# A change to a kernel

A Trainium2 kernel in raw Bass. Each change is traced through the code before it is run; then its result is given, and at the end why.

## The inputs

From the reference program:

~~~python
kernel_name = 'mk_macaron_d1_jaxref_r8_7b8864'
_drawn_inputs = setup_inputs
def setup_inputs(seed: int=0):
    np.random.seed(seed)
    _w = jnp.asarray
    def _L0_attn_setup():
        import jax, jax.numpy as jnp
        import numpy as np
        B, S, E, H, G = (2, 256, 256, 16, 4)
        D = E // H
        key = jax.random.key(seed)
        ks = jax.random.split(key, 7)
        scale = 1.0 / np.sqrt(E)
        x = jax.random.normal(ks[0], (B, S, E), dtype=jnp.float32)
        Wq = jax.random.normal(ks[1], (H, E, D), dtype=jnp.float32) * scale
        bq = jax.random.normal(ks[2], (H, D), dtype=jnp.float32) * 0.02
        Wk = jax.random.normal(ks[3], (G, E, D), dtype=jnp.float32) * scale
        bk = jax.random.normal(ks[4], (G, D), dtype=jnp.float32) * 0.02
        Wv = jax.random.normal(ks[5], (G, E, D), dtype=jnp.float32) * scale
        bv = jax.random.normal(ks[6], (G, D), dtype=jnp.float32) * 0.02
        return {'x': x, 'Wq': Wq, 'bq': bq, 'Wk': Wk, 'bk': bk, 'Wv': Wv, 'bv': bv}
    _L0_attn_in = _L0_attn_setup()
    def _L0_ffn_setup():
        import jax, jax.numpy as jnp
        import numpy as np
        H, I, E = (256, 512, 8)
        B, S = (2, 256)
        key = jax.random.key(seed)
        ks = jax.random.split(key, 5)
        scale = 0.02
        return {'hidden_states': jax.random.normal(ks[0], (B, S, H), dtype=jnp.float32), 'router_w': jax.random.normal(ks[1], (H, E), dtype=jnp.float32) * scale, 'gate_w': jax.random.normal(ks[2], (E, H, I), dtype=jnp.float32) * scale, 'up_w': jax.random.normal(ks[3], (E, H, I), dtype=jnp.float32) * scale, 'down_w': jax.random.normal(ks[4], (E, I, H), dtype=jnp.float32) * scale}
    _L0_ffn_in = _L0_ffn_setup()
    _d = {'L0_attn_x': _L0_attn_in['x'], 'L0_attn_Wq': _L0_attn_in['Wq'], 'L0_attn_bq': _L0_attn_in['bq'], 'L0_attn_Wk': _L0_attn_in['Wk'], 'L0_attn_bk': _L0_attn_in['bk'], 'L0_attn_Wv': _L0_attn_in['Wv'], 'L0_attn_bv': _L0_attn_in['bv'], 'L0_ffn_router_w': _L0_ffn_in['router_w'], 'L0_ffn_gate_w': _L0_ffn_in['gate_w'], 'L0_ffn_up_w': _L0_ffn_in['up_w'], 'L0_ffn_down_w': _L0_ffn_in['down_w']}
    _x0 = _d['L0_attn_x']
    _d['L0_attn_x'] = jax.random.normal(jax.random.fold_in(jax.random.key(seed), 1), (8, 256, 256), dtype=_x0.dtype)
    del _x0
    return _d
def setup_inputs(seed=0):
    import zlib
    import numpy as np
    out = dict(_drawn_inputs(seed))
    spreads = {}
    factors = {'L0_attn_bq': 8.0,
     'L0_attn_bk': 8.0,
     'L0_ffn_router_w': 4.376,
     'L0_ffn_gate_w': 4.08,
     'L0_ffn_up_w': 4.045,
     'L0_ffn_down_w': 4.043}
    for name, (base, spread) in spreads.items():
        noise = np.random.default_rng([zlib.crc32(name.encode()), seed]).standard_normal(out[name].shape)
        drawn = base * np.exp(spread * noise) if base else spread * noise
        out[name] = jnp.asarray(drawn.astype(out[name].dtype))
    for name, factor in factors.items():
        out[name] = (out[name] * factor).astype(out[name].dtype)
    return out
~~~

## The kernel

This version passes the check below. Parts that the changes do not touch are left out, as marked.

~~~python
from contextlib import ExitStack
import concourse.bass as bass
import numpy as np
from concourse import mybir
F32 = mybir.dt.float32
BF16 = mybir.dt.bfloat16
I32 = mybir.dt.int32
ALU = mybir.AluOpType
ACT = mybir.ActivationFunctionType
AX = mybir.AxisListType
P = 128
B, S, H = 8, 256, 256
T = B * S
NT = T // P
C = H // P
TB = S // P
NE, I = 8, 512
# ... lines 18 to 21 left out
SUB = 32
# ... lines 23 to 28 left out
NH, NG, D = 16, 4, 16
HG = NH // NG
# ... lines 31 to 33 left out
NEG = -1e30
Q_PART = (0, 0, 0, 2, 1, 1)
K_PART = (2, 1, 0, 0, 0, 1)
KROWS = len(Q_PART) * D
# ... lines 38 to 43 left out
XG, OB, QB, VB = NE, 4, 3, 4
FIRST_B = (5, 6)
FIRST = 5
STAGE = 8
EARLY_STEPS = 3
# ... lines 49 to 54 stand in the diff
CONST_N = sum(CONST.values())
CONSTB = {"identb": P, "before": P, "ones": P, "iota": P, "toks": NT * 2, "mask": HG * P}
CONSTB_AT = dict(zip(CONSTB, np.cumsum([0] + list(CONSTB.values())[:-1]).tolist()))
CONSTB_N = sum(CONSTB.values())
def split_partitions(a, n):
    (row, p), *cols = a.ap
    return bass.AP(a.tensor, a.offset, [[row * (p // n), n], [row, p // n], [1, int(np.prod([c for _, c in cols]))]])
# ... lines 62 to 67 left out
def constants():
    p = np.arange(P)
    f = np.zeros((P, CONST_N), np.float32)
    b = np.zeros((P, CONSTB_N), np.float32)
    def put(a, at, name, v):
        v = np.asarray(v, np.float32).reshape(-1, np.asarray(v).shape[-1])
        a[:, at[name]:at[name] + v.shape[1]] = v
    put(f, CONST_AT, "ident", np.eye(P))
    put(f, CONST_AT, "desc", NE - np.arange(NE)[None])
    put(f, CONST_AT, "lower", (np.arange(NE)[None, :] < np.arange(NE)[:, None]).reshape(1, -1))
    put(f, CONST_AT, "srow", np.arange(NSB)[None])
    put(f, CONST_AT, "base", P * np.arange(NE)[None])
    put(f, CONST_AT, "end", P * (np.arange(NE)[None] + 1))
    put(f, CONST_AT, "over", P * (NE - 1 - np.arange(NE)[None]))
    put(f, CONST_AT, "prow", p[:, None])
    put(f, CONST_AT, "parity", p[:, None] // D % 2 == np.arange(2)[None])
    toks = np.zeros((P, NT, 2))
    toks[:, :, 0] = P * np.arange(NT)[None] - PAD
    toks[:, :, 1] = p[:, None]
    put(b, CONSTB_AT, "toks", toks.reshape(P, -1))
    put(b, CONSTB_AT, "identb", np.eye(P))
# ... lines 89 to 95 stand in the diff
    with ExitStack() as ctx:
        def sb(name, shape, dt=F32):
            return ctx.enter_context(nc.sbuf_tensor(name, shape, dt))
# ... lines 99 to 102 left out
        rows = dram("rows", (T, H))
        x2d = dram("x2d", (T, H))
# ... lines 105 to 109 left out
        wq_s = sb("wq_s", [P, C, NH * D])
        wkv_s = sb("wkv_s", [P, C, 2 * NG * D])
        bq_s = sb("bq_s", [P, 5])
        bk_s = sb("bk_s", [NG * D, 1])
        bv_s = sb("bv_s", [P, NG * D])
# ... lines 115 to 155 left out
        tf = sb("tf", [P, NSB])
        sidx = sb("sidx", [P, NS], I32)
        gidx = sb("gidx", [P, NS], I32)
# ... lines 159 to 165 stand in the diff
        for name, d in shapes:
            n = int(np.prod(d))
            names = "abc"[:len(d)]
            views[name] = area[:, at_:at_ + n].rearrange(f"p ({' '.join(names)}) -> p {' '.join(names)}",
                                                         **dict(zip(names, d)))
            at_ += n
# ... lines 172 to 178 stand in the diff
            n = int(np.prod(shape))
            names = "abc"[:len(shape)]
            v = area[:, at:at + n]
# ... lines 182 to 184 left out
            return v, at + n
        xT, used = part(0, 2, C, P)
        xs, used = part(used, 2, H)
        sil, used = part(used, 2, I)
        hT, used = part(used, 2, IC, P)
        ob, used = part(used, OB, H)
        xg, used = part((QB - 1) * NH * S // 2, XG, H)
        k32 = sb("k32", [NG * D, S])
# ... lines 193 to 209 stand in the diff
        rc = sb("rc", [P, TB, HG])
        at = sb("at", [P, TB, HG * D])
        bank = [ctx.enter_context(nc.psum_tensor(f"bank{i}", [P, 512], F32)) for i in range(8)]
        bankm = bank[6][:, 0:P].bitcast(BF16)
        def cst(name):
            return cf[:, CONST_AT[name]:CONST_AT[name] + CONST[name]]
        def cstb(name):
            return cb[:, CONSTB_AT[name]:CONSTB_AT[name] + CONSTB[name]]
        ident, identb = cst("ident"), cstb("identb")
# ... lines 219 to 229 left out
        s_one = sem("s_one")
# ... lines 231 to 236 left out
        s_xs = [sem(f"s_xs{k}") for k in range(3)]
# ... lines 238 to 273 left out
        a_q0 = sem("a_q0")
        a_q32 = sem("a_q32")
        a_k32 = sem("a_k32")
        a_v = sem("a_v")
        a_vt = sem("a_vt")
        a_vp = sem("a_vp")
# ... lines 280 to 283 left out
        a_qs = [sem(f"a_qs{i}") for i in range(QB)]
        a_a = sem("a_a")
        a_am = sem("a_am")
        a_nm = sem("a_nm")
        a_mp = sem("a_mp")
        a_ms = sem("a_ms")
        a_mq = [sem(f"a_mq{i}") for i in range(QB)]
        a_st = sem("a_st")
        a_e = sem("a_e")
# ... lines 293 to 296 left out
        a_x3 = sem("a_x3")
# ... lines 298 to 304 left out
        def ln_sums(k, t, seen):
            if t % TB == 0:
                nc.vector.wait_ge(s_x[t // TB], 16 * (k + 1))
            nc.vector.bn_stats(bn[:, t, :], xt[:, t, :]).then_inc(dve, 1)
            seen[0] += 1
        def ln_stats(k, i, seen):
            t0, t1 = tiles(k, i)
            nc.vector.wait_ge(dve, seen[0])
            for t in range(t0, t1):
                nc.vector.bn_aggr(mv[:, t, :], bn[:, t, :]).then_inc(dve, 1)
            seen[0] += t1 - t0
            nc.vector.wait_ge(dve, seen[0])
            link(nc.vector.tensor_scalar(ve[:, t0:t1], mv[:, t0:t1, 1], EPS, None, ALU.add), seen)
            link(nc.vector.tensor_scalar(hv[:, t0:t1], ve[:, t0:t1].bitcast(I32), 1, None,
                                         ALU.arith_shift_right), seen)
            nc.vector.tensor_scalar(rs[:, t0:t1], hv[:, t0:t1], -1.0, RSQRT_MAGIC,
                                    ALU.mult, ALU.add).then_inc(s_st[k], 1)
# ... lines 322 to 332 left out
        def newton(v, r, n, done, seen, steps=range(3)):
            for step in steps:
# ... lines 335 to 338 left out
                if step < 2:
# ... lines 340 to 342 left out
        def newton_dve(v, r, n, done, seen, beside=()):
# ... lines 344 to 352 left out
            for step in range(3):
# ... lines 354 to 358 left out
                if step < 2:
                    then(last)
            last.then_inc(done, 1)
        def ln_newton(k, i, seen, eng=nc.gpsimd):
            t0, t1 = tiles(k, i)
            v, r, n = ve[:, t0:t1], rsf[:, t0:t1], nw[:, t0:t1]
            eng.wait_ge(s_st[k], i + 1)
            if eng is nc.gpsimd:
                newton(v, r, n, s_rs[k], seen)
                return
            beside = [lambda t=t: ln_sums(k, t, seen) for t in range(*tiles(k, i + 1))] if k == 1 and i == 0 else ()
            newton_dve(v, r, n, s_rs[k], seen, beside)
# ... lines 371 to 383 left out
        def round_stats_next(b, seen):
            nc.vector.wait_ge(s_x[b + 5], 32)
            for t in range(TB * (b + 5), TB * (b + 6)):
                mark(nc.vector.bn_stats(bn[:, t, :], xt[:, t, :]), seen)
        def round_stats_done(b, seen):
            nc.vector.wait_ge(a_x3, NG * B if b == FINAL else NG * b)
            for t in range(TB * (b - 1), NT if b == FINAL else TB * b):
                mark(nc.vector.bn_stats(bn[:, t, :], xt[:, t, :]), seen)
# ... lines 392 to 409 left out
        def round_newton(b, seen, *part):
            eng, steps = (nc.vector, newton_dve) if b == FINAL else (nc.gpsimd, newton)
            eng.wait_ge(s_st[2], b + 1)
            steps(of_round(ve[:], b), of_round(rsf, b), of_round(nw[:], b), s_rs[2], seen, *part)
# ... lines 414 to 419 left out
        def ln_apply(b, eng=nc.vector, which=range(TB)):
            done, n = (s_rs[1], 1 + (b >= 1) + (b >= 4)) if b < 5 else (s_rs[2], b - 4)
            eng.wait_ge(done, n)
            if b >= 2:
                eng.wait_ge(s_xp[1], b - 1)
                eng.wait_ge(s_xn, TB * b)
            for i in which:
                t = TB * b + i
                eng.tensor_scalar(xn[:, b % 2, i, :], xt[:, t, :], mv[:, t, 0:1], rsf[:, t:t + 1],
                                  ALU.subtract, ALU.mult).then_inc(s_xn, 1)
        def ln_transpose(k, b, ps):
            if k == 0:
                nc.tensor.wait_ge(s_x[b], 16)
            elif k == 1:
                nc.tensor.wait_ge(s_xn, TB * (b + 1))
            else:
                nc.tensor.wait_ge(a_x3, NG * (b + 1))
            src = xn[:, b % 2] if k == 1 else xt[:, TB * b:TB * b + TB]
            o = ps[:].rearrange("p (c s) -> p c s", c=C)
            for i in range(TB):
                for c in range(C):
                    last = nc.tensor.transpose(o[:, c, i * P:(i + 1) * P],
                                               src[:, i, c * P:(c + 1) * P], ident)
            last.then_inc(s_xp[k], 1)
        def ln_evacuate(k, b, ps):
            nc.scalar.wait_ge(s_xp[k], b + 1)
            dst = xnT[:, b % 2] if k < 2 else xnrT[:]
            nc.scalar.copy(dst, ps[:].rearrange("p (c s) -> p c s", c=C)).then_inc(s_xs[k], 1)
# ... lines 448 to 459 left out
        def logits_first(b):
            pe = nc.tensor
            pe.wait_ge(s_xs[0], b + 1)
# ... lines 463 to 471 left out
        def logits(b, ps):
            pe = nc.tensor
            pe.wait_ge(s_xs[2], b + 1)
# ... lines 475 to 506 left out
        def write_rows(eng, b):
            eng.wait_ge(a_x3, NG * (b + 1))
            eng.dma_start(rows[S * b:S * b + S, :].rearrange("(t p) f -> p t f", p=P),
                          xt[:, TB * b:TB * b + TB, :]).then_inc(s_rowa if b < BA else s_rowb, 16)
        def route_choice(l, phase, seen, parts=(0, 1, 2)):
# ... lines 512 to 517 left out
            if 0 in parts:
# ... lines 519 to 523 left out
                link(v.tensor_reduce(mxt, sgt, AX.X, ALU.max), seen)
            if 1 in parts:
                link(v.tensor_tensor(eqt, sgt, mxt.unsqueeze(2).to_broadcast([P, n, NE]), ALU.is_equal), seen)
                link(v.tensor_tensor(eqt, eqt, desc, ALU.mult), seen)
                link(v.tensor_reduce(pmt, eqt, AX.X, ALU.max), seen)
                v.tensor_tensor(oh[:, t0:t1], desc, pmt.unsqueeze(2).to_broadcast([P, n, NE]),
                                ALU.is_equal).then_inc(s_oh[l], 1)
            if 2 in parts:
                mark(v.tensor_copy(valst[:, :, 0:2], cstb("toks").rearrange("p (t k) -> p t k", k=2)[:, t0:t1]), seen)
# ... lines 533 to 659 left out
                nc.tensor.matmul(ps[:], identb, cstb("mask"), start=True, stop=True)
# ... lines 661 to 685 left out
        def rest_ranks_pe(l, ranks):
# ... lines 687 to 694 left out
            for t in range(TA, NT):
                last = pe.matmul(ranks[:, P + NE:P + 2 * NE], cstb("ones"), oh[:, t, :],
# ... lines 697 to 794 left out
        def ffn_gate_up(l, j, off):
# ... lines 796 to 800 left out
            for m, done in ((0, f_gp), (1, f_up)):
                ps = bank[2 * m + j % 2]
                for c in range(C):
                    w = (m * C + c) * I
                    if j == MIX:
                        for q in range(NQ):
                            last = pe.matmul(ps[SUB * q:SUB * q + SUB, :], xT[:, j % 2, c, SUB * q:SUB * q + SUB],
                                             stage[:, q, w:w + I], start=(c == 0), stop=(c == C - 1),
                                             tile_position=(0, SUB * q))
                    elif mixed(j):
# ... lines 811 to 819 left out
        def ffn_down(l, n, off):
# ... lines 821 to 827 left out
            for i in range(IC):
                at = 2 * C * I + i * H
                if n == MIX:
                    for q in range(NQ):
                        last = pe.matmul(bank[6][SUB * q:SUB * q + SUB, 0:H], hT[:, n % 2, i, SUB * q:SUB * q + SUB],
                                         stage[:, q, at:at + H], start=(i == 0), stop=(i == IC - 1),
                                         tile_position=(0, SUB * q))
                else:
                    last = pe.matmul(bank[6][:, 0:H], hT[:, n % 2, i, :],
                                     W[:, bass.ds(off + at, H)] if mixed(n) else W[:, off + at:off + at + H],
# ... lines 838 to 857 left out
        def ffn_pe(l):
            pe = nc.tensor
            offs = [(tile_of(j) % NE) * WE for j in range(NP)]
            for j in range(NP):
                if j == 0:
# ... lines 863 to 865 left out
                    else:
                        ln_transpose(2, B - 1, bank[4])
# ... lines 868 to 888 left out
        def ffn_act(l):
            a = nc.scalar
            def copy_tile(n):
# ... lines 892 to 894 left out
                a.copy(xT[:, n % 2], bank[5][:, 0:H].rearrange("p (c s) -> p c s", c=C)).then_inc(f_xs[l], 1)
# ... lines 896 to 917 left out
            for j in range(NP):
                if j == 0:
                    copy_tile(0)
                    if l == 1:
                        ln_evacuate(2, B - 1, bank[4])
# ... lines 923 to 940 left out
        def ffn_dve(l, seen):
            v = nc.vector
            def finish(n):
# ... lines 944 to 947 left out
                v.scalar_tensor_tensor(out=ob[:, n % OB, :], in0=bank[6][:, 0:H],
# ... lines 949 to 1004 left out
        def a_proj_q(b, ps=bank[7], halves=(0, 1)):
            pe = nc.tensor
            if 0 in halves:
                pe.wait_ge(s_xs[1], b + 1)
            for m in halves:
                for c in range(C):
                    last = pe.matmul(ps[:, m * S:(m + 1) * S], wq_s[:, c, m * P:(m + 1) * P],
                                     xnT[:, b % 2, c, :], start=(c == 0), stop=(c == C - 1))
            if 1 in halves:
                last.then_inc(a_q, 1)
        def a_proj_kv(b, ps=bank[6]):
            for c in range(C):
                last = nc.tensor.matmul(ps[:, 0:S], wkv_s[:, c, :], xnT[:, b % 2, c, :],
                                        start=(c == 0), stop=(c == C - 1))
            last.then_inc(a_kv, 1)
# ... lines 1020 to 1024 left out
        def a_proj_q0():
            for m in range(2):
                for c in range(C):
                    last = nc.tensor.matmul(PRO_Q0[:, m * S:(m + 1) * S], wq0_s[:, c, m * P:(m + 1) * P],
                                            xnT[:, 0, c, :], start=(c == 0), stop=(c == C - 1))
            last.then_inc(a_q0p, 1)
        def a_queries_first():
# ... lines 1032 to 1039 stand in the diff
            for o in range(2):
                v.tensor_scalar(k0[:, o, :], PRO_KR[:, 0:S], bq_s[:, 4:5], cst("parity")[:, o:o + 1],
                                ALU.add, ALU.mult).then_inc(a_k0, 1)
        def a_vt_act(b, ps=bank[6]):
            a = nc.scalar
            a.wait_ge(a_kv, b + 1)
            if b >= 1:
                a.wait_ge(a_vp, b)
            a.copy(vT[NG * D:P], ps[NG * D:P, 0:S]).then_inc(a_vt, 1)
        def a_vt_pe(b, ps=bank[6]):
            nc.tensor.wait_ge(a_vt, b + 1)
            nc.tensor.wait_ge(a_k32, b + 1)
            for i in range(TB):
                last = nc.tensor.transpose(ps[:, S + i * NG * D:S + (i + 1) * NG * D],
                                           vT[NG * D:P, i * P:(i + 1) * P], ident[NG * D:P, NG * D:P])
            last.then_inc(a_vp, 1)
        def a_split_act(b, ps=bank[7]):
            a = nc.scalar
            a.wait_ge(a_q, b + 1)
# ... lines 1059 to 1066 stand in the diff
            if b >= 2:
                a.wait_ge(a_qs[(b - 2) % QB], stacks_written(b - 2))
            a.wait_ge(a_q32, b + 1)
            a.copy(qp[:, b % 2, 0], q32[:]).then_inc(a_qh, 1)
            a.wait_ge(a_k32, b + 1)
            a.copy(kp[:, b % 2, 0], k32[:]).then_inc(a_qh, 1)
        def a_split_act3(b):
            a = nc.scalar
            a.wait_ge(a_qr, 2 * b + 1)
            a.copy(qp[:, b % 2, 1], qr[:]).then_inc(a_qm, 1)
            a.wait_ge(a_qr, 2 * b + 2)
            a.copy(kp[:, b % 2, 1], kr[:]).then_inc(a_qm, 1)
        def a_split_dve(b, ps=bank[6]):
            a_split_k(b, ps)
            a_split_v(b, ps)
        def a_split_k(b, ps=bank[6]):
# ... lines 1083 to 1086 left out
            v.tensor_scalar(k32[:], ps[0:NG * D, 0:S], bk_s[:], None, ALU.add).then_inc(a_k32, 1)
        def a_split_v(b, ps=bank[6]):
            v = nc.vector
            v.wait_ge(a_vp, b + 1)
            v.tensor_tensor(V[:, b % VB, :, :, 0:D],
                            ps[:, S:S + TB * NG * D].rearrange("p (t g d) -> p t g d", t=TB, g=NG),
                            bv_s[:].rearrange("p (g d) -> p g d", g=NG).unsqueeze(1).to_broadcast([P, TB, NG, D]),
                            ALU.add).then_inc(a_v, 1)
        def a_split_dve2(b, v=nc.vector):
# ... lines 1096 to 1098 left out
            v.tensor_tensor(qr[:], q32[:], qp[:, b % 2, 0], ALU.subtract).then_inc(a_qr, 1)
            v.wait_ge(a_qh, 2 * b + 2)
            v.tensor_tensor(kr[:], k32[:], kp[:, b % 2, 0], ALU.subtract).then_inc(a_qr, 1)
        def a_split_dve3(b, v=nc.vector):
            v.wait_ge(a_qm, 2 * b + 1)
            v.tensor_tensor(qp[:, b % 2, 2], qr[:], qp[:, b % 2, 1], ALU.subtract).then_inc(a_ql, 1)
            v.wait_ge(a_qm, 2 * b + 2)
            v.tensor_tensor(kp[:, b % 2, 2], kr[:], kp[:, b % 2, 1], ALU.subtract).then_inc(a_ql, 1)
        def a_stack(sp, b, parts=range(3)):
            r = b % QB
            if b >= QB and 0 in parts:
                sp.wait_ge(a_st, 3 * NG * (b - QB + 1))
# ... lines 1111 to 1119 stand in the diff
                for k in [k for k, q in enumerate(K_PART) if q == part]:
                    sp.dma_start(Ks[k * D:k * D + D, r].rearrange("d g s -> d (g s)"), third).then_inc(a_qs[r], 16)
        def stacks_written(b):
            return 16 * (len(Q_PART) + len(K_PART)) * (b // QB + 1)
# ... lines 1124 to 1130 stand in the diff
            pe = nc.tensor
            if k == 0:
                pe.wait_ge(a_q0, 2)
                pe.wait_ge(a_k0, 2)
# ... lines 1135 to 1159 stand in the diff
            b, g = divmod(m, NG)
            r = b % QB
            if g == 0 and u == 0:
                pe.wait_ge(a_qs[r], stacks_written(b))
            n = 3 * m + u
# ... lines 1165 to 1178 stand in the diff
                nc.vector.wait_ge(a_a, i + 1)
                a_max_of(0, *first_unit(i))
        def a_max_dve(m, u):
            b, g = divmod(m, NG)
            n = 3 * m + u
            nc.vector.wait_ge(a_a, n + 1)
# ... lines 1185 to 1197 stand in the diff
            if b >= 1:
                v.wait_ge(a_mp, b)
            v.tensor_scalar(nmx[:], mxa[:, b % 2], -1.0, None, ALU.mult).then_inc(a_nm, 1)
# ... lines 1201 to 1215 stand in the diff
            r = b % QB
            if n == 0 and u == 0:
                pe.wait_ge(a_qs[0], stacks_written(0))
            if g == 0 and u == 0:
# ... lines 1220 to 1234 stand in the diff
            if u == 0 and n >= 2:
                a.wait_ge(a_o, n - 1)
            a.activation(PT[:, n % 2, u * 512:(u + 1) * 512], bank[u][:], ACT.Exp,
# ... lines 1238 to 1246 stand in the diff
            pe = nc.tensor
            b, g = divmod(n, NG)
            pe.wait_ge(a_pm, 2 * n + 2)
            pe.wait_ge(a_v, b + 1)
# ... lines 1251 to 1259 stand in the diff
                                 tile_position=(0, 32 * h))
            last.then_inc(a_o, 1)
# ... lines 1262 to 1269 left out
        def a_heads_pe(n):
            pe = nc.tensor
            pe.wait_ge(a_os, n + 1)
            if n > LATE:
                pe.wait_ge(a_x3, n - 1)
            elif n == LATE:
                pe.wait_ge(a_am, 3 * NG * B)
            elif n >= 1:
                pe.wait_ge(a_x3, n)
# ... lines 1279 to 1281 left out
        def heads(n):
            return heads_bank(n)[:, 0:S].rearrange("p (t h d) -> p t h d", t=TB, h=HG)
        def a_heads_sum(n, seen):
            nc.vector.wait_ge(a_ot, n + 1)
            mark(nc.vector.reciprocal(rc[:], heads(n)[:, :, :, D]), seen)
        def a_heads_div(n, seen):
            nc.vector.wait_ge(dve, seen[0])
            mark(nc.vector.tensor_tensor(at[:].rearrange("p t (h d) -> p t h d", h=HG), heads(n)[:, :, :, 0:D],
                                         rc[:].unsqueeze(3).to_broadcast([P, TB, HG, D]), ALU.mult), seen)
        def a_heads_add(n, seen):
            b, g = divmod(n, NG)
# ... lines 1293 to 1299 stand in the diff
        PRO_Q0 = bank[4]
        def groups_at(n):
# ... lines 1302 to 1305 left out
        def _(sp):
            for b in range(B):
                sp.dma_start(xt[:, TB * b:TB * b + TB, :],
                             x[S * b:S * b + S, :].rearrange("(t p) f -> p t f", p=P)).then_inc(s_x[b], 16)
            def load_expert(e):
                n = WE // 3
                for m in range(3):
                    sp.dma_start(W[:, e * WE + m * n:e * WE + (m + 1) * n],
# ... lines 1314 to 1316 left out
            for e in range(EARLY, NE):
                sp.wait_ge(s_pace, e - EARLY + 1)
                load_expert(e)
            for dst, src in ((wq_s[:], wq.rearrange("(c p) e -> p c e", p=P)),
                             (wkv_s[:], wkv.rearrange("(c p) e -> p c e", p=P)),
                             (bq_s[:], bq), (bk_s[:], bk), (bv_s[:], bv)):
                sp.dma_start(dst, src).then_inc(s_aw, 16)
            for dst, src in ((wkr_s, wkr.rearrange("(c p) e -> p c e", p=P)),
                             (wq0_s[:], wq0.rearrange("(c p) e -> p c e", p=P))):
                sp.dma_start(dst, src).then_inc(s_aw, 16)
            sp.wait_ge(s_fin[0], 1)
            for b in range(B):
                sp.dma_start(xt[:, TB * b:TB * b + TB, :],
                             x2d[S * b:S * b + S, :].rearrange("(t p) f -> p t f", p=P)).then_inc(s_x[b], 16)
            sp.dma_start(Ks[KROWS:KROWS + 1].rearrange("o r g s -> o (r g s)"), onerow).then_inc(s_one, 16)
            a_stack(sp, 0)
            a_stack(sp, 1)
            a_stack(sp, 2)
            for b in range(B):
                if b + 1 < B:
                    a_max_row(sp, b + 1)
                if b + 3 < B:
                    a_stack(sp, b + 3)
        @block.gpsimd
        def _(p):
            seen = [0]
            nc.gpsimd.memset(V[:], 0.0).then_inc(s_const, 1)
            p.wait_ge(s_const, 1)
            nc.gpsimd.memset(V[:, :, :, :, D:D + 1], 1.0).then_inc(s_const, 1)
            p.wait_ge(s_const, 2)
            ffn_pool(0, seen)
# ... lines 1348 to 1359 stand in the diff
                b, g = divmod(n, NG)
                if g < TB and b + 4 < B:
                    ln_apply(b + 4, p, (g,))
# ... lines 1363 to 1374 left out
        def _(a):
# ... lines 1376 to 1378 left out
            for b in range(B):
                if b >= 2:
                    a.wait_ge(s_lp[0], b - 1)
                ln_evacuate(0, b, bank[6 + b % 2])
                if b == BA:
                    route_exp(0, 0)
# ... lines 1385 to 1402 stand in the diff
                more = n + 1 < NG * B
                prep = b + 3 < B
                if more:
                    a_exp(n + 1, 0)
                if prep and g == 1:
                    a_split_act2(b + 3)
                if prep and g == 2:
                    a_split_act3(b + 3)
# ... lines 1411 to 1413 left out
                if g == 2 and b >= 1:
                    ln_evacuate(2, b - 1, bank[6])
                    write_rows(a, b - 1)
                a_values_copy(n)
                if prep and g == 0:
                    a_split_act(b + 3)
                    a_vt_act(b + 3)
# ... lines 1421 to 1424 left out
                if g == 3 and b + 4 < B:
                    ln_evacuate(1, b + 4, bank[6])
# ... lines 1427 to 1429 left out
        def _(v):
            seen = [0]
            v.memset(R1[:, 0:4, :], 0.0).then_inc(s_zero, 1)
            v.memset(avg, 1.0 / H).then_inc(s_avg, 1)
# ... lines 1434 to 1437 left out
            ln_stats(0, 0, seen)
            ln_newton(0, 0, seen, v)
# ... lines 1440 to 1450 left out
            ln_stats(0, 1, seen)
            normalise(0, 0)
            ln_newton(0, 1, seen, v)
# ... lines 1454 to 1459 left out
            ln_stats(1, 0, seen)
            ln_newton(1, 0, seen, v)
            ln_apply(0)
            ln_stats(1, 1, seen)
# ... lines 1464 to 1484 stand in the diff
                *first, m = groups_at(n) or (NG * B,)
                more = m < NG * B
# ... lines 1487 to 1489 left out
                for e in first:
# ... lines 1491 to 1542 left out
        def _(pe):
# ... lines 1544 to 1547 left out
            for b in range(B):
                if b >= 2:
                    pe.wait_ge(s_xs[0], b - 1)
                ln_transpose(0, b, bank[6 + b % 2])
# ... lines 1552 to 1567 left out
            ln_transpose(1, 0, PRO_T[0])
            a_proj_q(0, PRO_Q[0])
            a_proj_kv(0, PRO_KV[0])
            a_proj_q0()
            a_vt_pe(0, PRO_KV[0])
            a_proj_kr()
# ... lines 1574 to 1586 stand in the diff
            pe.wait_ge(a_q32, 2)
            a_proj_q(2, PRO_Q[2], (0,))
            a_neg_pe(0)
# ... lines 1590 to 1611 stand in the diff
                if g == 1 and b + 3 < B:
                    a_vt_pe(b + 3)
                if g == 2 and b >= 1:
                    pe.wait_ge(a_ms, min(b + 2, B))
                    if b >= 2:
                        pe.wait_ge(s_ls, b - 1)
# ... lines 1618 to 1624 stand in the diff
                if g == 1:
                    if b >= 2:
                        pe.wait_ge(s_ls, b - 1)
# ... lines 1628 to 1639 stand in the diff
                    pe.wait_ge(s_ls, b - 1)
                    warm(5, bank[6])
# ... lines 1642 to 1645 left out
                if n >= 1:
                    pe.wait_ge(a_q32, min(b + 4, B))
                    a_heads_pe(n - 1)
                if g == 3 and b + 4 < B:
                    pe.wait_ge(a_ms, b + 2)
                    if b >= 1:
                        pe.wait_ge(s_ls, b)
                    ln_transpose(1, b + 4, bank[6])
# ... lines 1654 to 1656 left out
def kernel(**inputs):
    import concourse.bacc as bacc
    from concourse.bass_utils import run_bass_kernel_spmd
    a = {k: np.asarray(v) for k, v in inputs.items()}
    cf, cbf = constants()
    import ml_dtypes
    wq = a["L0_attn_Wq"].reshape(NH // 2, 2, H, D).transpose(2, 1, 3, 0).reshape(H, -1)
    bq = a["L0_attn_bq"].reshape(NH // 2, 2, D).transpose(1, 2, 0).reshape(2, P)
    wq0 = a["L0_attn_Wq"].reshape(NH // 2, 2, H, D).transpose(2, 1, 0, 3).reshape(H, -1)
    bq0 = a["L0_attn_bq"].reshape(NH // 2, 2, D).transpose(1, 0, 2).reshape(2, P)
    group = np.arange(P) // (2 * D)
    bkr = a["L0_attn_bk"].reshape(NG, D)[group, np.arange(P) % D]
    wkr = a["L0_attn_Wk"].reshape(NG, H, D)[group, :, np.arange(P) % D]
    arrays = {
        "x": a["L0_attn_x"].reshape(T, H),
        "wq": np.ascontiguousarray(wq),
        "bq": np.ascontiguousarray(np.concatenate([bq, bq0, bkr[None]]).T),
        "wkv": np.concatenate([a["L0_attn_Wk"].transpose(1, 2, 0).reshape(H, -1),
                               a["L0_attn_Wv"].transpose(1, 0, 2).reshape(H, -1)], 1),
        "wkr": np.ascontiguousarray(wkr.T),
        "wq0": np.ascontiguousarray(wq0),
        "bk": np.ascontiguousarray(a["L0_attn_bk"].T).reshape(NG * D, 1),
        "bv": np.ascontiguousarray(np.broadcast_to(a["L0_attn_bv"].reshape(1, -1), (P, NG * D))),
        "router": a["L0_ffn_router_w"],
        "wall": np.concatenate([a[n].reshape(NE, -1, P, a[n].shape[-1]).transpose(0, 2, 1, 3).reshape(NE * P, -1)
                                for n in ("L0_ffn_gate_w", "L0_ffn_up_w", "L0_ffn_down_w")], 1),
        "constf": cf, "constb": cbf.astype(ml_dtypes.bfloat16),
        "onerow": np.ones((1, QB * NG * S), ml_dtypes.bfloat16),
# ... lines 1685 to 1688 left out
    out = nc.dram_tensor("out", (T, H), F32, kind="ExternalOutput").ap()
    macaron(nc, *args, out)
    r = run_bass_kernel_spmd(nc, [arrays], core_ids=[0])
    return r.results[0]["out"].reshape(B, S, H)
~~~

## The check

Each version is built for the chip and then run in the instruction-level simulator with its race detector on. The run must end, and the outputs must be finite and agree with the reference within bounds. A version can fail by a data race, a semaphore race, a deadlock, NaN or inf, wrong values, a read of memory that it has not written, or a refusal by the build. The simulator fills memory that was never written with NaN and refuses most reads of bytes that still belong to an earlier tile.

## Change 1, to the kernel above

~~~diff
--- before.py
+++ after.py
@@ -49,6 +49,9 @@
 SIDE = (0, 2)
 FINAL = B - 1
 NQV = 4
+QW = 64
+NQB = S // QW
+BLOCKS = ((3, 0, 2 * P),), ((2, 0, 2 * P), (0, 3 * QW, 2 * P)), ((1, 0, P),)
 LATE = NH // 4 * B - 7
 CONST = {"ident": P, "desc": NE, "lower": NE * NE, "srow": NSB, "base": NE, "end": NE, "over": NE, "prow": 1, "parity": 2}
 CONST_AT = dict(zip(CONST, np.cumsum([0] + list(CONST.values())[:-1]).tolist()))
@@ -89,7 +92,8 @@
     put(b, CONSTB_AT, "before", p[:, None] < p[None, :])
     put(b, CONSTB_AT, "ones", np.ones((1, P)))
     put(b, CONSTB_AT, "iota", p[None, :])
-    put(b, CONSTB_AT, "mask", np.tile(np.where(p[None, :] > p[:, None], NEG, 0.0), (1, HG)))
+    half = np.arange(QW)
+    put(b, CONSTB_AT, "mask", np.tile(np.where(half[None, :] > half[:, None], NEG, 0.0), (P // QW, HG * P // QW)))
     return f, b
 def macaron(nc, x, wq, bq, wkv, wkr, wq0, bk, bv, router, wall, constf, constb, onerow,
             out):
@@ -159,7 +163,7 @@
         ms = sb("ms", [P, 3, NS])
         half = QB * NH * S // 2
         full = QB * (NH + NG) * S // 2
-        shapes = (("xt", (NT, H)), ("q32", (2, S)), ("qr", (2, S)), ("qp", (2, 3, S)), ("xn", (2, TB, H)),
+        shapes = (("xt", (NT, H)), ("q32", (NQB, 2, QW)), ("qr", (NQB, 2, QW)), ("qp", (2, 3, S)), ("xn", (2, TB, H)),
                   ("xnT", (2, C, S)), ("PT", (2, 3 * 512)))
         area = sb("area", [P, full + sum(int(np.prod(d)) for _, d in shapes)])
         views, at_ = {}, full
@@ -172,7 +176,7 @@
         xt, q32, qr, xn, xnT, PT = (views[name] for name in ("xt", "q32", "qr", "xn", "xnT", "PT"))
         PTf = PT.rearrange("p a b -> p (a b)")
         qp = views["qp"].rearrange("p a b c -> p (a b c)").bitcast(BF16).rearrange(
-            "p (r k m s) -> p r k m s", r=2, k=3, m=2)
+            "p (r k i m q) -> p r k i m q", r=2, k=3, i=NQB, m=2)
         stage = area[:, half:half + NQ * WE].rearrange("p (q n) -> p q n", q=NQ)
         avg = area[:, 0:P]
         def part(at, *shape):
@@ -193,17 +197,17 @@
         kr = sb("kr", [NG * D, S])
         vT = sb("vT", [P, S])
         kp = JV[0:NG * D, 0:2 * 3 * S].rearrange("p (r k s) -> p r k s", r=2, k=3)
-        Qs = area[:, 0:half].bitcast(BF16).rearrange("p (r h s) -> p r h s", r=QB, h=NH)
+        Qs = area[:, 0:half].bitcast(BF16).rearrange("p (r h i n) -> p r h i n", r=QB, h=NH // 2, i=NQB)
         Ks = area[:, half:full].bitcast(BF16).rearrange("p (r h s) -> p r h s", r=QB, h=NG)
         V = sb("V", [P, VB, TB, NG, 2 * D])
-        mxa = sb("mxa", [P, 2, TB, NH])
-        nmx = sb("nmx", [P, TB, NH], BF16)
-        mT = sb("mT", [NH, S], BF16)
+        mxa = sb("mxa", [P, 2, NH // 2, NQB])
+        nmx = sb("nmx", [P, NH // 2, NQB], BF16)
+        mT = sb("mT", [NH // 2 * NQB, P], BF16)
         fin = sb("fin", [1, 2])
         hh = PTf[:, 4 * I:6 * I].rearrange("p (r i) -> p r i", r=2)
         J1 = PTf[:, 0:NT * NV * NSB // 2].bitcast(BF16).rearrange("p (t k j) -> p t k j", t=NT, k=NV)
         wkr_s = xnrT[:].rearrange("p c s -> p (c s)")[:, 0:C * P].rearrange("p (c e) -> p c e", c=C)
-        q0 = PTf[:, 3 * 512:3 * 512 + 2 * S].rearrange("p (m s) -> p m s", m=2)
+        q0 = PTf[:, 3 * 512:3 * 512 + 2 * S].rearrange("p (i m q) -> p i m q", i=NQB, m=2)
         k0 = PTf[:, 4 * 512:4 * 512 + 2 * S].rearrange("p (o s) -> p o s", o=2)
         OT = sb("OT", [P, 2, S])
         wq0_s = OT
@@ -1032,8 +1036,8 @@
             a = nc.scalar
             a.wait_ge(a_q0p, 1)
             for m in range(2):
-                a.activation(q0[:, m, :], PRO_Q0[:, m * S:(m + 1) * S], ACT.Identity,
-                             bias=bq_s[:, 2 + m:3 + m]).then_inc(a_q0, 1)
+                a.activation(q0[:, :, m, :], PRO_Q0[:, m * S:(m + 1) * S].rearrange("p (i q) -> p i q", i=NQB),
+                             ACT.Identity, bias=bq_s[:, 2 + m:3 + m]).then_inc(a_q0, 1)
         def a_keys_first():
             v = nc.vector
             v.wait_ge(a_kr, 1)
@@ -1059,8 +1063,8 @@
             if b >= 1:
                 a.wait_ge(a_qr, 2 * b)
             for m in range(2):
-                last = a.activation(q32[:, m, :], ps[:, m * S:(m + 1) * S], ACT.Identity,
-                                    bias=bq_s[:, m:m + 1])
+                last = a.activation(q32[:, :, m, :], ps[:, m * S:(m + 1) * S].rearrange("p (i q) -> p i q", i=NQB),
+                                    ACT.Identity, bias=bq_s[:, m:m + 1])
             last.then_inc(a_q32, 1)
         def a_split_act2(b):
             a = nc.scalar
@@ -1111,9 +1115,9 @@
             for part in parts:
                 ready = (a_qh, a_qm, a_ql)[part]
                 sp.wait_ge(ready, 2 * b + 1)
-                third = qp[:, b % 2, part].rearrange("p m s -> p (m s)")
+                third = qp[:, b % 2, part].rearrange("p i m q -> p (i m q)")
                 for k in [k for k, q in enumerate(Q_PART) if q == part]:
-                    sp.dma_start(Qs[k * D:k * D + D, r].rearrange("d h s -> d (h s)"),
+                    sp.dma_start(Qs[k * D:k * D + D, r].rearrange("d h i n -> d (h i n)"),
                                  third).then_inc(a_qs[r], 16)
                 sp.wait_ge(ready, 2 * b + 2)
                 third = kp[:, b % 2, part]
@@ -1124,7 +1128,7 @@
         def a_max_row(sp, b):
             r = b % QB
             sp.wait_ge(a_ms, b + 1)
-            sp.dma_start(Qs[KROWS:KROWS + 1, r].rearrange("o h s -> o (h s)"), mT[:]).then_inc(a_mq[r], 16)
+            sp.dma_start(Qs[KROWS:KROWS + 1, r].rearrange("o h i n -> o (h i n)"), mT[:]).then_inc(a_mq[r], 16)
         def first_unit(i):
             return i // 6 * 2 + i % 2, i // 2 % 3, bank[(3, 4, 6, 7)[i % 4]]
         def a_first_max_pe(k):
@@ -1135,25 +1139,22 @@
             if k >= 2:
                 pe.wait_ge(a_am, 2 * (k - 1))
             pair = [first_unit(2 * k + i) for i in range(2)]
-            for h in range(HG):
-                for g, u, o in pair:
-                    rows32 = slice(2 * D * g, 2 * D * (g + 1))
-                    head = HG * g + h if u == 0 else HG * g + 2 * (u - 1) + h
-                    if u == 0:
-                        pe.matmul(o[:, h * P:(h + 1) * P], q0[rows32, head % 2, 0:P],
-                                  k0[rows32, head // 2 % 2, 0:P], start=(h == 0), stop=False,
-                                  tile_position=(2 * D * g, 0))
-                    elif h < 2:
-                        pe.matmul(o[:, h * S:(h + 1) * S], q0[rows32, head % 2, P:S],
-                                  k0[rows32, head // 2 % 2, :], start=(h == 0), stop=False,
-                                  tile_position=(2 * D * g, 0))
+            for h in range(2):
+                for i, at, step in BLOCKS[k % 3]:
+                    w = QW * (i + 1)
+                    for g, u, o in pair:
+                        rows32 = slice(2 * D * g, 2 * D * (g + 1))
+                        pe.matmul(o[:, h * step + at:h * step + at + w],
+                                  q0[rows32, i].rearrange("p m q -> p (m q)"), k0[rows32, h, 0:w],
+                                  start=(h == 0 and at == 0), stop=False, tile_position=(2 * D * g, 0))
             for g, u, o in pair:
                 a_max_mask(u, o).then_inc(a_a, 1)
         def a_max_mask(u, o):
-            if u == 0:
-                return nc.tensor.matmul(o[:], identb, cstb("mask"), start=False, stop=True)
-            return nc.tensor.matmul(o[:].rearrange("p (h k) -> p h k", h=2)[:, :, P:S], identb,
-                                    cstb("mask")[:, 0:2 * P].rearrange("p (h k) -> p h k", h=2),
+            diagonal = (slice(3 * QW, 4 * QW), slice(2 * QW, 4 * QW), slice(QW, 2 * QW))[u]
+            wide = (2 * P, 2 * P, P)[u]
+            n = diagonal.stop - diagonal.start
+            return nc.tensor.matmul(o[:, 0:2 * wide].rearrange("p (h k) -> p h k", h=2)[:, :, diagonal], identb,
+                                    cstb("mask")[:, 0:2 * n].rearrange("p (h k) -> p h k", h=2),
                                     start=False, stop=True)
         def a_max_pe(m, u):
             pe = nc.tensor
@@ -1165,14 +1166,11 @@
             if n >= 2:
                 pe.wait_ge(a_am, n - 1)
             o = bank[3 + n % 2]
-            if u == 0:
-                for h in range(HG):
-                    pe.matmul(o[:, h * P:(h + 1) * P], Qs[0:KROWS, r, HG * g + h, 0:P],
-                              Ks[0:KROWS, r, g, 0:P], start=(h == 0), stop=False)
-            else:
-                for h in range(2):
-                    pe.matmul(o[:, h * S:(h + 1) * S], Qs[0:KROWS, r, HG * g + 2 * (u - 1) + h, P:S],
-                              Ks[0:KROWS, r, g, :], start=(h == 0), stop=False)
+            for h in range(2):
+                for i, at, step in BLOCKS[u]:
+                    w = QW * (i + 1)
+                    pe.matmul(o[:, h * step + at:h * step + at + w], Qs[0:KROWS, r, 2 * g + h, i, :],
+                              Ks[0:KROWS, r, g, 0:w], start=(h == 0 and at == 0), stop=False)
             a_max_mask(u, o).then_inc(a_a, 1)
         def a_first_max_dve(k):
             for i in range(2 * k, 2 * k + 2):
@@ -1185,13 +1183,12 @@
             a_max_of(b, g, u, bank[3 + n % 2])
         def a_max_of(b, g, u, o):
             v = nc.vector
-            if u == 0:
-                v.tensor_reduce(mxa[:, b % 2, 0, HG * g:HG * g + HG],
-                                o[:].rearrange("p (h k) -> p h k", h=HG), AX.X, ALU.max).then_inc(a_am, 1)
-            else:
-                h0 = HG * g + 2 * (u - 1)
-                v.tensor_reduce(mxa[:, b % 2, 1, h0:h0 + 2],
-                                o[:].rearrange("p (h k) -> p h k", h=2), AX.X, ALU.max).then_inc(a_am, 1)
+            o = o[:, 0:(2 * S, 2 * S, S)[u]].rearrange("p (h k) -> p h k", h=2)
+            out = mxa[:, b % 2, 2 * g:2 * g + 2]
+            if u == 1:
+                v.tensor_reduce(out[:, :, 0], o[:, :, 3 * QW:4 * QW], AX.X, ALU.max)
+                o = o[:, :, 0:3 * QW]
+            v.tensor_reduce(out[:, :, (3, 2, 1)[u]], o, AX.X, ALU.max).then_inc(a_am, 1)
         def a_neg_dve(b):
             v = nc.vector
             v.wait_ge(a_am, 3 * NG * (b + 1))
@@ -1201,15 +1198,13 @@
         def a_neg_pe(b):
             pe = nc.tensor
             pe.wait_ge(a_nm, b + 1)
-            for i in range(TB):
-                last = pe.transpose(bankm[0:NH, i * P:(i + 1) * P], nmx[:, i, :], identb)
-            last.then_inc(a_mp, 1)
+            pe.transpose(bankm[0:NH // 2 * NQB, 0:P], nmx[:].rearrange("p h i -> p (h i)"), identb).then_inc(a_mp, 1)
         def a_neg_copy(b):
             v = nc.vector
             v.wait_ge(a_mp, b + 1)
             if b >= 1:
                 v.wait_ge(a_mq[(b - 1) % QB], 16 * ((b - 1) // QB + 1))
-            v.tensor_copy(mT[:], bankm[0:NH, 0:S]).then_inc(a_ms, 1)
+            v.tensor_copy(mT[:], bankm[0:NH // 2 * NQB, 0:P]).then_inc(a_ms, 1)
         def a_scores(n, u):
             pe = nc.tensor
             b, g = divmod(n, NG)
@@ -1220,15 +1215,13 @@
                 pe.wait_ge(a_mq[r], 16 * (b // QB + 1))
             if n >= 1:
                 pe.wait_ge(a_e, 3 * (n - 1) + u + 1)
-            if u < 2:
-                rhs = Qs[0:KROWS + 1, r, HG * g + 2 * u:HG * g + 2 * u + 2, :]
-                o = bank[u][:].rearrange("p (h q) -> p h q", h=2)
-                k0 = 0
-            else:
-                rhs = Qs[0:KROWS + 1, r, HG * g:HG * g + HG, P:S]
-                o = bank[u][:].rearrange("p (h q) -> p h q", h=HG)
-                k0 = P
-            pe.matmul(o, Ks[0:KROWS + 1, r, g, k0:k0 + P], rhs, start=True, stop=True).then_inc(a_st, 1)
+            i0, k0 = ((0, 0), (2, 0), (2, P))[u]
+            for h in range(2):
+                o = bank[u][:, h * S:(h + 1) * S].rearrange("p (m i q) -> p i m q", m=2, i=2)
+                last = pe.matmul(o, Ks[0:KROWS + 1, r, g, k0:k0 + P],
+                                 Qs[0:KROWS + 1, r, 2 * g + h, i0:i0 + 2].rearrange("p i (m q) -> p i m q", m=2),
+                                 start=True, stop=True)
+            last.then_inc(a_st, 1)
         def a_exp(n, u):
             a = nc.scalar
             a.wait_ge(a_st, 3 * n + u + 1)
@@ -1238,9 +1231,9 @@
                          scale=D ** -0.5).then_inc(a_e, 1)
         def a_mask(n):
             p = nc.gpsimd
-            for u, src in ((2, PT[:, n % 2, 0:1024].rearrange("p (h q) -> p h q", h=HG)[:, :, 0:P]),
-                           (3, PT[:, n % 2, 1024:1536].rearrange("p (h q) -> p h q", h=HG))):
-                p.wait_ge(a_e, 3 * n + u)
+            for u in (0, 2):
+                src = PT[:, n % 2, 512 * u:512 * u + 512].rearrange("p (h q) -> p h q", h=HG)
+                p.wait_ge(a_e, 3 * n + u + 1)
                 p.affine_select(out=src, in_=src, compare_op=ALU.is_ge, fill=0.0, base=0,
                                 pattern=[[0, HG], [1, P]], channel_multiplier=-1).then_inc(a_pm, 1)
         def a_values(n):
@@ -1251,9 +1244,10 @@
             if n >= 1:
                 pe.wait_ge(a_os, n)
             c0 = (n % 2) * S
+            early = PT[:, n % 2, 0:1024].rearrange("p (u h q) -> p h u q", u=2, h=HG)
             for h in range(HG):
-                pe.matmul(bank[5][32 * h:32 * h + 32, c0:c0 + S], V[:, b % VB, 0, g, :],
-                          PT[:, n % 2, h * S:(h + 1) * S], start=True, stop=False, tile_position=(0, 32 * h))
+                pe.matmul(bank[5][32 * h:32 * h + 32, c0:c0 + S].rearrange("p (u q) -> p u q", u=2),
+                          V[:, b % VB, 0, g, :], early[:, h], start=True, stop=False, tile_position=(0, 32 * h))
             for h in range(HG):
                 last = pe.matmul(bank[5][32 * h:32 * h + 32, c0 + P:c0 + S], V[:, b % VB, 1, g, :],
                                  PT[:, n % 2, 1024 + h * P:1024 + (h + 1) * P], start=False, stop=True,
@@ -1293,7 +1287,7 @@
             nc.vector.wait_ge(dve, seen[0])
             xs = xt[:, TB * b:TB * b + TB, HG * D * g:HG * D * (g + 1)]
             nc.vector.tensor_tensor(xs, xs, at[:], ALU.add).then_inc(a_x3, 1)
-        PRO_T = (bank[6], bank[0], bank[0], bank[0])
+        PRO_T = (bank[6], bank[0], bank[0], bank[6])
         PRO_Q = (bank[7], bank[1], bank[1])
         PRO_KV = (bank[5], bank[2], bank[5])
         PRO_KR = bank[2]
@@ -1348,12 +1342,12 @@
             ln_newton(1, 1, seen)
             ln_apply(2, p)
             a_split_dve3(0, p)
+            ln_newton(1, 2, seen)
             a_split_dve2(1, p)
             a_split_dve3(1, p)
             a_split_dve2(2, p)
+            a_mask(0)
             a_split_dve3(2, p)
-            ln_newton(1, 2, seen)
-            a_mask(0)
             for n in range(NG * B):
                 if n + 1 < NG * B:
                     a_mask(n + 1)
@@ -1385,18 +1379,23 @@
             route_exp(0, 1)
             ffn_act(0)
             ln_evacuate(1, 0, PRO_T[0])
-            for b in range(3):
+            for b in range(2):
                 a_split_act(b, PRO_Q[b])
                 a_vt_act(b, PRO_KV[b])
                 a_split_act2(b)
                 if b == 0:
                     a_queries_first()
-                ln_evacuate(1, b + 1, PRO_T[b + 1])
-                if b < 2:
-                    a_split_act3(b)
+                    ln_evacuate(1, 1, PRO_T[1])
+                a_split_act3(b)
+            ln_evacuate(1, 2, PRO_T[2])
             a_max_row(a, 0)
+            a_split_act(2, PRO_Q[2])
+            a_vt_act(2, PRO_KV[2])
+            ln_evacuate(1, 3, PRO_T[3])
             for u in range(3):
                 a_exp(0, u)
+                if u == 0:
+                    a_split_act2(2)
             a_split_act3(2)
             for n in range(NG * B):
                 b, g = divmod(n, NG)
@@ -1464,21 +1463,20 @@
             v.wait_ge(s_const, 2)
             for t in range(*tiles(1, 2)):
                 ln_sums(1, t, seen)
+            ln_stats(1, 2, seen)
             ln_apply(1)
             a_split_dve(0, PRO_KV[0])
             a_split_dve2(0)
             a_keys_first()
             for k in range(6):
                 a_first_max_dve(k)
-                if k == 1:
-                    ln_stats(1, 2, seen)
                 if k == 2:
                     a_split_k(1, PRO_KV[1])
                 if k == 3:
                     a_split_v(1, PRO_KV[1])
-                    ln_apply(3)
             a_neg_dve(0)
             a_neg_copy(0)
+            ln_apply(3)
             a_split_dve(2, PRO_KV[2])
             for n in range(NG * B):
                 b, g = divmod(n, NG)
@@ -1574,13 +1572,12 @@
             ln_transpose(1, 1, PRO_T[1])
             a_first_max_pe(0)
             a_first_max_pe(1)
-            a_proj_q(1, PRO_Q[1], (0,))
+            a_proj_q(1, PRO_Q[1])
             a_first_max_pe(2)
-            a_proj_q(1, PRO_Q[1], (1,))
+            a_first_max_pe(3)
             a_proj_kv(1, PRO_KV[1])
-            a_first_max_pe(3)
+            a_first_max_pe(4)
             a_vt_pe(1, PRO_KV[1])
-            a_first_max_pe(4)
             pe.wait_ge(s_xs[1], 2)
             ln_transpose(1, 2, PRO_T[2])
             a_first_max_pe(5)
@@ -1590,22 +1587,24 @@
             a_proj_q(2, PRO_Q[2], (1,))
             pe.wait_ge(a_v, 1)
             a_proj_kv(2, PRO_KV[2])
+            pe.wait_ge(a_ms, 1)
+            ln_transpose(1, 3, PRO_T[3])
+            pe.wait_ge(s_one, 16)
             pe.wait_ge(s_xs[1], 3)
-            ln_transpose(1, 3, PRO_T[3])
-            a_vt_pe(2, PRO_KV[2])
-            pe.wait_ge(s_one, 16)
-            pe.wait_ge(s_xs[1], 4)
+            pe.wait_ge(a_q32, 3)
             for u in range(3):
                 a_scores(0, u)
+            a_vt_pe(2, PRO_KV[2])
             for n in range(NG * B):
                 b, g = divmod(n, NG)
                 *first, m = groups_at(n) or (NG * B,)
                 if n + 1 < NG * B:
                     a_scores(n + 1, 0)
                 for e in first:
-                    for u in range(3):
-                        a_max_pe(e, u)
-                if m < NG * B:
+                    if n:
+                        for u in range(3):
+                            a_max_pe(e, u)
+                if m < NG * B and n:
                     a_max_pe(m, 0)
                 if n + 1 < NG * B:
                     a_scores(n + 1, 1)
@@ -1618,7 +1617,7 @@
                     ln_transpose(2, b - 1, bank[6])
                 if g == 3 and b >= 1:
                     logits(b - 1, bank[6])
-                if m < NG * B:
+                if m < NG * B and n:
                     a_max_pe(m, 1)
                 if n + 1 < NG * B:
                     a_scores(n + 1, 2)
@@ -1628,12 +1627,19 @@
                     pe.wait_ge(a_v, min(b + 4, B))
                 if n == 2 or g == 1 and 1 <= b < B - 1:
                     a_neg_pe(b + 1)
+                if n == 0:
+                    a_proj_q(3)
+                    a_proj_kv(3)
+                    pe.wait_ge(a_v, 3)
                 a_values(n)
-                if m < NG * B:
+                if n == 0:
+                    for e in (*first, m):
+                        for u in range(3):
+                            a_max_pe(e, u)
+                elif m < NG * B:
                     a_max_pe(m, 2)
-                if g == 0 and b + 3 < B:
-                    if n >= 2:
-                        pe.wait_ge(a_x3, n - 1)
+                if g == 0 and 1 <= b < B - 3:
+                    pe.wait_ge(a_x3, n - 1)
                     a_proj_q(b + 3)
                     a_proj_kv(b + 3)
                 if g == 0 and b == B - 3:
~~~

### Trace

1. The hunks in order.
- Constants add `QW`, `NQB` = 4 and `BLOCKS`. The mask becomes 64-wide triangles tiled (2, 8).
- `q32`, `qr`, `qp`, `Qs`, `q0`, `mxa`, `nmx` and `mT` are reshaped to (pair, block i, m, q).
- `a_queries_first` and `a_split_act` write strided views. `a_stack` and `a_max_row` flatten in the new order.
- The first-max, mask, max and reduce code follow the layout of `BLOCKS` on banks 3, 4, 6, 7.
- `a_neg_pe` and `a_neg_copy` become one transpose of 32 columns in bank 6.
- `a_scores`, `a_mask` and `a_values` use banks 0-2, `PT` and bank 5 in a new order.
- `PRO_T[3]` moves to bank 6. The Pool, ACT, DVE and PE queues are reordered, and for n == 0 the max units follow `a_values(0)`.

2. Sizes. `q32` holds 4·2·64 = 512, as before. `qp` has 3072 bf16, equal to 2·3·4·2·64. `Qs` per slot is 8·4·128 = 4096 = NH·S. The mask is 128 by 512, matching `HG * P`. `mT` is [32, 128] = 4096 elements, the length of the `Qs` row it fills.

3. Does the stack still put heads where readers look? `wq` is transposed to (m, d, pair), so partition = 8d + pair for each m. The source row is (i m q) = 512 and the destination `"d h i n -> d (h i n)"` walks d, pair, 512. Partition 8d + pair lands on row d, pair h. Group g then uses pairs 2g and 2g+1, as the readers index.

4. Batch 0 maxima. `wq0` gives partition 16·pair + d, so `rows32` holds both pairs of g. `k0[rows32, h]` zeroes the other parity, leaving pair 2g+h. For both units of a call u = k % 3, so `BLOCKS[k % 3]` suits the whole pair. The row tiles write different banks: (3,4), then (6,7).

5. Is causality kept? Block i needs keys 0 to 64(i+1). u=0: i=3, w=256. u=1: i=2, w=192 at 0, and i=0, w=64 at 192. u=2: i=1, w=128, step 128. Diagonals are 192:256; 128:192 and 192:256; 64:128. Rows are m·64+q, and the mask repeats over both halves. All agree.

6. Accumulation bits: only `h == 0 and at == 0` has start. By the Trainium skill's PSUM page, that clears the bank's bits and later matmuls without the flag overwrite where bits are clear. The mask matmul then adds on set bits. For u=2 only columns 0:256 are written, and `o[:, 0:S]` is all that is reduced.

7. Reduce: u=1 issues two reductions and only the second increments `a_am`. Is the first one covered? It precedes on the same DVE queue, which the PSUM page calls strict FIFO, so `a_am` follows both. Outputs go to i = 0 and 2; u=0 to 3; u=2 to 1. Every `mxa` element is written before `a_neg_dve` waits for `3 * NG * (b + 1)`.

8. Negated maxima: nmx [128, 32] bf16 transposes into `bankm[0:32, 0:128]`, also bf16. Row (h i), column (m q) is precisely the order of `"o h i n -> o (h i n)"`.

9. Scores: rhs and output both run (i, m, q). In the bank the layout is h, m, i, q, so head 2h+m owns 128 consecutive queries. Two starts in one bank clear bits, not data, and nothing accumulates afterwards. u=0 is early keys with early queries, u=1 early with late, u=2 late with late. `a_mask` takes u=0 and u=2 after `a_e` 3n+1 and 3n+3; the latter also implies u=1. `early[:, h]` has stride 512 between u halves, giving queries 0..255 in bank 5. The second matmul adds late keys to `c0 + P`. Consistent.

10. PE prologue banks.
- `a_first_max_pe(0)` overwrites bank 4 after `a_q0` reaches 2.
- k=1 takes banks 6 and 7, both read by ACT before that point in its queue.
- Bank 1 for projection 2 waits `a_q32` 2. Bank 5 for KV 2 waits `a_v` 1.
- Bank 6 for `ln_transpose(1, 3, ...)` waits `a_ms` 1, after the copy from `bankm`.
- Scores take bank 0 after `s_xs[1]` 3 and bank 1 after `a_q32` 3. Bank 2 was last read by `a_split_v(1)`, which DVE issues before `a_neg_copy(0)`, and by `a_vt_act(1)`, before `a_split_act(2)`. Both are covered.

11. Prologue deadlock? DVE after k=2 needs `a_kv` 2: PE issues `a_proj_kv(1)` after first-max 3, which needs only `a_am` 4. `a_split_v(1)` needs `a_vp` 2: `a_vt_pe(1)` follows first-max 4, which needs `a_am` 6, posted by k=2. ACT's `a_split_act3(1)` needs `a_qr` 4 from Pool, whose `ln_newton(1, 2)` needs the third `s_st[1]`; `ln_stats(1, 2)` now precedes `ln_apply(1)`. `ln_apply(3)` needs `s_rs[1]` 2, `s_xp[1]` 2 and `s_xn` 6, none waiting on later DVE work. The chain advances.

12. Around `a_exp(0, u)`: ACT reaches `a_split_act2(2)` after the first exp and needs `a_k32` 3, from DVE's `a_split_dve(2)`, whose `a_kv` 3 precedes the scores. Pool's `a_split_dve2(2, p)` gets `a_qh` 6 there, then `a_mask(0)` gets `a_e` 3, and `a_split_act3(2)` gets `a_qr` 6. `a_split_dve3(2, p)` follows. No cycle.

13. Loop trip n=0. PE issues scores for 1 (waits `a_e` 1, 2, 3), then `a_proj_q(3)` in bank 7 and `a_proj_kv(3)` in bank 6. The wait `s_xs[1]` 4 inside the former means bank 6 was evacuated. `a_v` 3 frees bank 5 before `a_values(0)`. None needs a DVE result from inside the loop. The max units follow, waiting `a_qs[1]` (stack 1, ready after `a_split_dve3(1, p)`) and `a_am`. DVE's loop body is left out; every PE item formerly ahead of `a_max_pe(m, 2)` still precedes it, and projection 3 came earlier, so its old waits remain satisfiable.

14. Later trips: n=1 runs `a_vt_pe(3)` after ACT's `a_vt_act(3)`. At n=4, b=1, `1 <= b < B - 3` projects batch 4, and the last is b=4, batch 7. With batch 3 at n=0 each is projected once. n=31 skips all of it.

15. Overlays: `q0` and `k0` lie at `PTf` 1536..2559, inside `PT[:, 1]`. `a_exp(1, 0)` writes there after `a_st` 4, posted behind every first-max matmul; the tensor page says matmuls complete in order. `xn` slot 0 for `ln_apply(4, p, ...)` waits `s_xp[1]` 3 and `s_xn` 8. `s_xn` has two incrementing engines, but the waits at 4, 6 and 8 chain them.

16. Weighing: no fault is found. The riskiest new access is `a_proj_kv(3)` into bank 6 at n=0 after the transpose there; `pe.wait_ge(s_xs[1], b + 1)` with b=3 closes it. The residue is the unprinted DVE loop and `groups_at`. The forecast is that the version passes.

Verdict before the run: it passes the check (chance of passing: 83 in 100).

### Result

The version passed the check. It also gave the right result on a Trainium2 chip.

## Why change 1 passed

A near version failed with a data race:

~~~text
PsumBankConflict: PSUM bank conflict (core 0): PE WRITE(bank5) and the earlier DVE READ(bank5) both use PSUM bank 5, partitions 0-31, and nothing orders them: the earlier instruction is DVE instruction #289 and engine PE is only synchronized with DVE instructions through #288.
Prior Instruction I-3407 : DVE TensorTensor wait:S[a_vp]>=3 out=[dt.float32@V_set+512:[[1024, 128], [32, 8], [1, 16]]] in=[dt.float32@bank5_set+256:[[512, 128], [1, 128]], dt.float32@bv_s_set:[[64, 128], [0, 2], [1, 64]]] op=AluOpType.add  update:S[a_v]++1
[cut]
~~~

From that version to this one:

~~~diff
--- before.py
+++ after.py
@@ -1631,4 +1631,5 @@
                     a_proj_q(3)
                     a_proj_kv(3)
+                    pe.wait_ge(a_v, 3)
                 a_values(n)
                 if n == 0:
~~~

The weakest place is bank 5 at n == 0. `PRO_KV[2]` is `bank[5]`, so DVE's `a_split_v(2, ...)` reads the transposed values there, and `a_values(0)` then writes bank 5 from PE. `a_values(0)` itself waits `a_pm` 2 and, of `a_v`, only 1. `a_split_v` posts `a_v` once per batch, so `pe.wait_ge(a_v, 3)` is met only after the third read completes.

The near version lacks just that line. Its message names the pair: a PE write to bank 5 against the DVE TensorTensor, `wait:S[a_vp]>=3`, `update:S[a_v]++1`, whose output at V+512 is slot 2. PE was ordered only through #288, likely `a_split_k(2, ...)`, since `a_vt_pe(2, ...)` waits `a_k32` 3.

In the earlier kernel the max units, all but `a_max_pe(m, 2)`, stood before `a_values(0)`. Unit 14 waits `a_am` 13, and the prologue posts 12, so the thirteenth comes from a loop reduction queued behind `a_split_dve(2, ...)`. That likely ordered the read; it needs at least two groups at n == 0, and `groups_at` is left out. The change puts those units after `a_values(0)` and supplies the explicit wait.

The PSUM page states the rule: engines must be ordered by bank × quadrant, because the chip does not arbitrate. The near version on a chip was not run.

The trace in hindsight. The forecast was right. The deciding step is 13: "`a_v` 3 frees bank 5 before `a_values(0)`", which is the line whose absence fails the near version. 

Step 16 put its riskiest access at bank 6 rather than bank 5, although step 13 had already closed bank 5. Step 13 did not notice that moving the max units behind `a_values(0)` likely took away the earlier ordering.

Step 13 rested on the left-out DVE loop and, for its stack 1 wait, on `groups_at`; step 16 says so. The pass settles the doubt that those lines might block the moved units.

To carry over. When a reordering moves semaphore-waiting instructions behind a PSUM write, list which other engine's reads those waits had ordered, and check that a wait on the last read of that bank still precedes the write.
